# A change to a kernel

A Trainium2 kernel in raw Bass. Each change is traced through the code before it is run; then its result is given, and at the end why.

## The inputs

The reference program's inputs, by name, type and shape:

~~~text
x: float32 [8, 256, 64, 64]
L0_conv_w_qkv: float32 [768, 256, 1, 1]
L0_conv_w_dw: float32 [768, 1, 5, 5]
L0_conv_w_pw: float32 [768, 8, 1, 1]
L0_conv_w_proj: float32 [256, 512, 1, 1]
L0_conv_bn_gamma: float32 [256]
L0_conv_bn_beta: float32 [256]
L0_conv_bn_mean: float32 [256]
L0_conv_bn_var: float32 [256]
L0_ffn_gate_w: float32 [256, 8]
L0_ffn_gate_b: float32 [8]
L0_ffn_w1: float32 [8, 256, 1024]
L0_ffn_b1: float32 [8, 1024]
L0_ffn_w2: float32 [8, 1024, 256]
L0_ffn_b2: float32 [8, 256]
~~~

## The kernel

This version passes the check below. Parts that the changes do not touch are left out, as marked.

~~~python
import concourse.bass as bass
from concourse import mybir
from contextlib import ExitStack
B, CH, HW = 8, 256, 64
NTOK = HW * HW
KC = CH // 128
TILE = 512
NT = NTOK // TILE
BLK = 4
POS = BLK * BLK
NB = HW // BLK
GRID = NB + 1
GG = GRID * GRID
NGRID = POS * GG
NTRT = -(-NGRID // 128)
# ... lines 16 to 19 left out
NE, CAP, FF = 8, 5120, 1024
FT = FF // 128
NSLOT = NE * CAP
TOKENS = B * NTOK
QUADS = TOKENS // TILE
NSB = CAP // TILE
FMAX = 3.4028234663852886e38
# ... lines 27 to 33 stand in the diff
class Ring:
    def __init__(self, size, keys):
        self.size, self.at = size, {k: (n % size, n // size) for n, k in enumerate(keys)}
        assert len(keys) % size == 0
        self.per = len(keys) // size
    def __getitem__(self, key):
        return self.at[key]
def nothing(*_):
    pass
# ... lines 43 to 48 stand in the diff
    ph["tr"](0)
    for t in range(NCHUNK):
        ph["conv"](t, 0)
        if t + 1 < NCHUNK:
            ph["qkv"](t + 1)
        ph["conv"](t, 1)
        if CHUNKS[t][0] == "k":
            ph["tr"](t + 1)
            ph["flush"](t)
        if CHUNKS[t][0] == "v":
            ph["flush"](t)
            ph["vka"](CHUNKS[t][1])
            if CHUNKS[t + 1][0] == "k":
# ... lines 62 to 84 stand in the diff
                                                if p and CHUNKS[t][0] != "q"),
               flush=lambda t: turn.append(("ct", t, 7)),
# ... lines 87 to 93 stand in the diff
    f32, u32 = mybir.dt.float32, mybir.dt.uint32
    ALU, ACT, AX = mybir.AluOpType, mybir.ActivationFunctionType, mybir.AxisListType
    G, T = psum_rings()
    with ExitStack() as ctx:
        def sb(name, shape, dt=f32):
            return ctx.enter_context(nc.sbuf_tensor(name, shape, dt))
        def sem(name):
            return ctx.enter_context(nc.semaphore(name))
        xt = [sb(f"xt{i}", [128, KC, TILE]) for i in range(2)]
        xn = sb("xn", [128, KC, NTOK])
# ... lines 104 to 108 left out
        kt = sb("kt", [128, NTRT * 128])
# ... lines 110 to 118 left out
        mean_w = sb("mean_w", [128, 128])
        eps = sb("eps", [128, 3])
        bias = sb("bias", [128, CH])
# ... lines 122 to 127 left out
        sidx = sb("sidx", [128, 4, 4], u32)
        con = sb("con", [128, NCON])
        dlog, kept, gidx = keep
        c_ = {k: con[:, a:b] for k, (a, b) in CON.items()}
        ident = c_["ident"]
# ... lines 133 to 145 stand in the diff
        zero = q0[:, 0, 0:1024]
        Gb = [ctx.enter_context(nc.psum_tensor(f"G{i}", [128, 512], f32)) for i in range(3)]
# ... lines 148 to 153 stand in the diff
        t_out = [sem(f"t_out{i}") for i in range(2)]
        v_out = [sem(f"v_out{i}") for i in range(2)]
        conv_done = sem("conv_done")
        k_full, k_out = sem("k_full"), sem("k_out")
        w_in = sem("w_in")
        setup = sem("setup")
        zset, zfill = sem("zset"), sem("zfill")
# ... lines 161 to 167 stand in the diff
        qe_out = [sem(f"qe_out{i}") for i in range(4)]
        rec_done = sem("rec_done")
        y1_out = [sem(f"y1_out{i}") for i in range(2)]
        var_done, sd_done, tn_done = sem("var_done"), sem("sd_done"), sem("tn_done")
        oh_done, sidx_done = sem("oh_done"), sem("sidx_done")
        sc_out = [sem(f"sc_out{i}") for i in range(4)]
# ... lines 174 to 177 left out
        XT = Ring(2, [("ln", u) for u in range(NT)] + [("proj", u) for u in range(NT)])
        def full(eng, b, key):
            bank, n = G[key]
            eng.wait_ge(g_full[bank], b * G.per + n + 1)
            return Gb[bank], g_out[bank]
        def tfull(eng, b, key):
            bank, n = T[key]
            eng.wait_ge(t_full[bank], b * T.per + n + 1)
            return Tb[bank], t_out[bank]
        def emptied(eng, b, key):
            bank, n = G[key]
            hold(eng, g_out[bank], b * G.per + n + 2)
        def grid_ready(eng, b, t_):
            for w in (NT - 3, NT - 2, NT - 1):
# ... lines 192 to 197 stand in the diff
            px, j0 = (2, 0) if pair == 0 else (0, 1)
            return grid[:, py, px:px + 2, i0:i0 + NB, j0:j0 + NB]
        block = ctx.enter_context(nc.Block())
        @block.sync
        def _(sp):
            loads = [(con[:, :], D["con"]), (wq[:, :, :, :], D["wq"]), (wp[:, :, :], D["wp"]), (pwt[:, :, :, :], D["pw"]),
                     (gate[:, :, :], D["gate_w"]), (gate_b[:, :], D["gate_b"].to_broadcast([128, NE]))]
            loads += [(bnr[:, i, :], D[k].to_broadcast([128, CH])) for i, k in
                      enumerate(("bn_gamma", "bn_beta", "bn_mean", "bn_var"))]
            for dst, src in loads:
                sp.dma_start(dst, src).then_inc(w_in, 16)
# ... lines 209 to 225 stand in the diff
                    if t_ < 2:
                        hold(sp, toep_done, b * 96 + 1)
                    else:
                        hold(sp, toep_done, b * 96 + 16 * (t_ - 1) + 1)
                    sp.dma_start(dwt[:, t_ % 2, :, :], D["dw"][t_, :, :, :]).then_inc(dwt_in[t_ % 2], 16)
# ... lines 231 to 279 left out
        def _(pool):
            for first in [*begin_at_1, k_out, toep_done, carried]:
                pool.sem_inc(first, 1)
            for i, first in enumerate(sc_out):
                pool.dma_start(prime[:, 6 + i, :], D["gate_b"].to_broadcast([128, NE])).then_inc(first, 16)
            nc.gpsimd.memset(zero, 0.0).then_inc(zset, 1)
            nc.gpsimd.memset(grid[:, :, :, :, :], 0.0).then_inc(setup, 1)
            nc.gpsimd.memset(ones[:, :], 1.0).then_inc(setup, 1)
            nc.gpsimd.memset(mean_w[:, :], 1.0 / CH).then_inc(setup, 1)
            nc.gpsimd.memset(dn[:, :, :], 0.0).then_inc(setup, 1)
            nc.gpsimd.memset(vt[:, :, :, 128:129], 1.0).then_inc(setup, 1)
            nc.gpsimd.memset(eps[:, 0:1], 1e-6).then_inc(setup, 1)
            nc.gpsimd.memset(eps[:, 1:2], 1e-5).then_inc(setup, 1)
            nc.gpsimd.memset(eps[:, 2:3], 1e-15).then_inc(setup, 1)
            hold(pool, w_in, 160)
            hold(pool, zfill, 16 * (NSLOT // 512))
            with pool.Fori(0, B) as b:
                for t_ in range(NCHUNK):
                    hold(pool, dwt_in[t_ % 2], b * 48 + 16 * (t_ // 2) + 16)
                    for g in range(NG):
                        n = NG * t_ + g
                        hold(pool, conv_done, b * 96 + n + 13)
                        nc.gpsimd.tensor_tensor(
# ... lines 303 to 305 left out
                            ALU.mult).then_inc(toep_done, 1)
                for u in range(NT):
                    hold(pool, sidx_done, b * 8 + u + 1)
                    for j in range(4):
                        nc.gpsimd.indirect_dma_start(
                            out=D["slots"], out_offset=bass.IndirectOffsetOnAxis(ap=sidx[:, u % 4, j:j + 1], axis=0),
                            in_=tn[u % 4][:, j, :], in_offset=None,
                            bounds_check=NSLOT - 1, oob_is_err=False).then_inc(sc_out[u % 4], 16)
# ... lines 314 to 316 left out
        def _(pe):
            def bank(b, key):
                i, n = G[key]
                pe.wait_ge(g_out[i], b * G.per + n + 1)
                return Gb[i], g_full[i]
            def tbank(b, key):
                i, n = T[key]
                pe.wait_ge(t_out[i], b * T.per + n + 1)
                return Tb[i], t_full[i]
            mm = nc.tensor.matmul
            pe.sem_inc(conv_done, 16)
# ... lines 328 to 349 stand in the diff
                            pe.wait_ge(ci_in[g], b * 96 + 16 * t_)
                    for w in range(NT):
                        o, done = bank(b, ("qkv", t_, w))
                        for k in range(KC):
                            last = mm(o[:, :], wq[:, k, t_, :], xn[:, k, w * TILE:(w + 1) * TILE],
                                      start=k == 0, stop=k == 1)
                        last.then_inc(done, 1)
                def tr(t_):
                    kind, h = CHUNKS[t_]
                    grid_ready(pe, b, t_)
                    def own_vk(m4):
                        i, n = T[("tr", t_, m4)]
                        pe.wait_ge(t_out[i], b * T.per + n + 2)
                        for j, m, n_ in tiles_of(m4):
                            last = mm(Kb[:, 0:129], ktn[0:n_, m, :], vt[0:n_, m4 % 2, j, :], start=m == 0, stop=m == NTRT - 1)
                        if m4 == NTR - 1:
                            last.then_inc(k_full, 1)
# ... lines 367 to 369 left out
                    for m4 in range(NTR):
                        o, done = tbank(b, ("tr", t_, m4))
                        for j, m, n_ in tiles_of(m4):
                            last = nc.tensor.transpose(o[0:n_, 128 * j:128 * j + 128], flat[:, 128 * m:128 * m + n_], ident)
                        last.then_inc(done, 1)
# ... lines 375 to 378 left out
                def conv(t_, half):
                    for g in range(8 * half, 8 * half + 8):
# ... lines 381 to 384 left out
                        if g % 2 == 0:
                            pe.wait_ge(v_out[i], b * 24 + n // 4 + 1)
                        o = Vb[i]
                        at = 256 * (g % 2)
                        for q in range(4):
                            y, x = q // 2, q % 2
                            last = mm(o[:, at:at + 256], toep[:, n % 4, q, :], conv_in[:, g, y:y + NB, x:x + NB],
                                      start=q == 0, stop=q == 3)
                        last.then_inc(conv_done, 1)
                        if g % 2 and g > 1 and CHUNKS[t_][0] != "q":
                            turn_conv(t_, g // 2 - 1)
                def turn_conv(t_, p):
                    n = NG * t_ + 2 * p
                    pe.wait_ge(v_out[(n // 2) % 2], b * 24 + n // 4 + 2)
                    o, done = tbank(b, ("ct", t_, p))
                    for i in range(4):
                        last = nc.tensor.transpose(o[:, 128 * i:128 * i + 128],
                                                   qe[:, (2 * p + i // 2) % 4, 128 * (i % 2):128 * (i % 2) + 128], ident)
                    last.then_inc(done, 1)
                def vka(h):
                    pe.wait_ge(k_out, b * 4 + 2 * h + 2)
                    for p in (6, 7):
                        i, n = T[("ct", 2 * h + 1, p)]
                        pe.wait_ge(t_out[i], b * T.per + n + 2)
                    for m in range(32):
                        hf, s = m // POS, m % POS
                        last = mm(Kb[:, 0:129], kta[:, hf, s, :], vta[:, hf, s, :], start=m == 0, stop=m == 31)
                    last.then_inc(k_full, 1)
# ... lines 413 to 418 left out
                def dens(s):
                    o, done = bank(b, ("den", s))
                    for c in range(4):
                        last = mm(o[0:64, :], dn[:, c, :], tile_of(c, s), start=c == 0, stop=c == 3)
                    last.then_inc(done, 1)
                def attend(s):
                    spread = c_["spread"].rearrange("p (c m) -> p c m", c=4)
                    for c in range(4):
                        o, done = bank(b, ("num", s, c))
                        mm(o[:, :], vk[:, c, :], tile_of(c, s), start=True, stop=True).then_inc(done, 1)
# ... lines 429 to 431 left out
                        mm(o[:, :], spread[0:64, c, :], den[s % 2], start=True, stop=True).then_inc(done, 1)
                def proj(s):
                    emptied(pe, b, ("inv", s, 3))
                    sl, n = XT[("proj", s)]
                    pe.wait_ge(xt_in[sl], (b * XT.per + n) * 16 + 16)
                    for i in range(2):
                        o, done = bank(b, ("proj", s, i))
                        for j in range(2):
                            at = (2 * i + j) * 128
                            oo = o[:, 256 * j:256 * j + 256]
                            for c in range(4):
                                mm(oo, ao[s % 2][:, c, at:at + 128], wp[:, c, :], start=c == 0, stop=False)
                            for k in range(KC):
# ... lines 445 to 457 stand in the diff
                        pe.wait_ge(t_out[i], b * T.per + n + 2)
                    for j in range(4):
                        for k in range(KC):
                            last = mm(o[:, NE * j:NE * j + NE], tnt[:, k, 128 * j:128 * j + 128], gate[:, k, :],
                                      start=k == 0, stop=k == 1)
                    last.then_inc(done, 1)
                def rank(s):
# ... lines 465 to 467 left out
                    mm(o[:, 0:32], c_["tri"], oh, start=True, stop=False)
                    for j in range(3):
                        for jj in range(j + 1, 4):
                            mm(o[:, NE * jj:NE * jj + NE], ones[:, :], oh[:, j, :], start=False, stop=(j == 2))
                    for j in range(4):
# ... lines 473 to 479 stand in the diff
                if kind != "q" and p:
                    turned(eng, b, t_, p - 1, mine, copy)
                if p % 2 != mine:
                    continue
                g = 2 * p
                n = NG * t_ + 2 * p
                i = (n // 2) % 2
                eng.wait_ge(conv_done, b * 96 + n + 2 + 16)
                if kind != "q" and p >= 2:
                    j, m = T[("ct", t_, p - 2)]
                    eng.wait_ge(t_full[j], b * T.per + m + 1)
                elif kind != "q" and t_ > 0 or t_ == 4 and p < 2:
                    j, m = T[("ct", t_ - 1, 6 + p)]
                    eng.wait_ge(t_full[j], b * T.per + m + 1)
                elif kind != "q":
                    for k in (g % 4, g % 4 + 1):
                        eng.wait_ge(qe_out[k], b * 128 + 16)
                else:
                    for k in (g % 4, g % 4 + 1):
                        eng.wait_ge(qe_out[k], (b * 8 + 4 * h + g // 4) * 16 + 16)
                (copy if kind == "v" else relu)(qe[:, g % 4:g % 4 + 2, :].rearrange("p g n -> p (g n)"), Vb[i][:, :], v_out[i])
# ... lines 501 to 506 stand in the diff
                d = dst[:, hf, :, 16 * p:16 * p + 16].rearrange("p s (g c) -> p g c s", g=2)
                copy(d, o[:, :].rearrange("p (g h c s) -> p g h c s", g=2, h=2, c=8)[:, :, hf, :, :], done if hf else None)
# ... lines 509 to 514 stand in the diff
            with act.Fori(0, B) as b:
                def relu(dst, src, done):
                    A(dst, src, ACT.Relu).then_inc(done, 1)
                def copy(dst, src, done):
# ... lines 519 to 538 stand in the diff
                        o, done = full(act, b, ("qkv", t_, w))
                        ins = A(grid_view(w), o[:, :].rearrange("p (x i j) -> p x i j", x=2, i=NB), ACT.Copy)
                        if kind == "q":
                            if t_ == 4 and w == 0:
                                act.wait_ge(zfill, 16 * (NSLOT // 512))
                            ins = A(qr[h][:, w * TILE:(w + 1) * TILE], o[:, :], ACT.Relu)
                        ins.then_inc(done, 1)
                def tr(t_):
# ... lines 547 to 554 left out
                def dens(s):
                    o, done = full(act, b, ("den", s))
                    if s >= 2:
                        full(act, b, ("inv", s - 2, 3))
                    A(den[s % 2], o[0:64, :], ACT.Identity, bias=eps[0:64, 2:3]).then_inc(done, 1)
                def attend(s):
                    for c in range(4):
                        if c >= 2:
                            emptied(act, b, ("inv", s, c - 2))
                        elif s:
                            emptied(act, b, ("inv", s - 1, c + 2))
                        o, done = full(act, b, ("num", s, c))
                        A(num[c % 2], o[:, :], ACT.Copy).then_inc(done, 1)
# ... lines 568 to 579 stand in the diff
            V = nc.vector
            here = [0]
            def link0(ins):
                here[0] += 1
                ins.then_inc(chain0, 1)
# ... lines 585 to 587 left out
            dve.sem_inc(bn_eps, 1)
# ... lines 589 to 592 left out
            V.tensor_tensor(bias[:, :], bnr[:, 1, :], bnr[:, 2, :], ALU.subtract).then_inc(setup, 1)
            V.tensor_tensor(wp[:, :, :], wp[:, :, :], bnr[:, 0:1, :].to_broadcast([128, 4, CH]), ALU.mult).then_inc(setup, 1)
            V.tensor_copy(carry[:, :], c_["carry0"]).then_inc(setup, 1)
            dve.wait_ge(setup, 11)
            with dve.Fori(0, B) as b:
                here = [0]
                def link(ins):
                    here[0] += 1
                    ins.then_inc(chain, 1)
                    dve.wait_ge(chain, b * LINKS + here[0])
                def relu(dst, src, done):
                    V.tensor_scalar_max(dst, src, 0.0).then_inc(done, 1)
                def copy(dst, src, done):
# ... lines 606 to 633 stand in the diff
                        o, done = full(dve, b, ("qkv", t_, w))
                        ins = V.tensor_copy(grid_view(w), o[:, :].rearrange("p (x i j) -> p x i j", x=2, i=NB))
                        if kind == "q":
                            if t_ == 4 and w == 1:
                                dve.wait_ge(zfill, 16 * (NSLOT // 512))
                            ins = V.tensor_scalar_max(qr[h][:, w * TILE:(w + 1) * TILE], o[:, :], 0.0)
                        ins.then_inc(done, 1)
                def kv(c):
                    h, conv = c % 2, c // 2
                    dve.wait_ge(k_full, b * 4 + 2 * h + conv + 1)
                    V.tensor_tensor(vk[:, c, :], Kb[:, 0:128], c_["gmask"], ALU.mult)
                    V.tensor_scalar(dn[:, c, 16 * c:16 * c + 16], c_["gm16"], Kb[:, 128:129], None, ALU.mult)\
                        .then_inc(k_out, 1)
                def tr(t_):
                    for m4 in range(1, NTR, 2):
                        o, done = tfull(dve, b, ("tr", t_, m4))
                        o = o[:, :].rearrange("p (j c) -> p j c", j=4)
                        n, rows = len(tiles_of(m4)), tiles_of(m4)[-1][2]
                        if CHUNKS[t_][0] == "k":
                            relu(ktn[0:rows, 4 * m4:4 * m4 + n, :], o[0:rows, 0:n, :], done)
                        else:
                            copy(vt[0:rows, m4 % 2, 0:n, 0:128], o[0:rows, 0:n, :], done)
# ... lines 656 to 662 stand in the diff
                    for c in range(4):
                        o, done = full(dve, b, ("inv", s, c))
                        emptied(dve, b, ("num", s, c))
                        for i in range(2):
                            src = [a.rearrange("p (q x i j) -> p q x i j", q=4, x=4, i=2)[:, :, :, i, :]
                                   for a in (num[c % 2], o[:, :])]
                            dst = ao[s % 2][:, c, 256 * i:256 * i + 256].rearrange("p (q j x) -> p q x j", q=4, x=4)
                            ins = V.tensor_tensor(dst, src[0], src[1], ALU.mult)
                        ins.then_inc(done, 1)
                def proj(s):
# ... lines 673 to 681 left out
                    for j in range(4):
                        ins = V.bn_stats(st[:, j, 0:6], y1[s % 2][:, j, :])
                    link(ins)
                    dve.nop(nofuse=True)
                    for j in range(4):
                        ins = V.bn_aggr(st[:, j, 6:8], st[:, j, 0:6])
                    ins.then_inc(var_done, 1)
                    dve.wait_ge(sd_done, b * NT + s + 1)
                    link(V.reciprocal(st[:, :, 14:15], st[:, :, 8:9]))
                    dve.wait_ge(sc_out[s % 4], (b * 2 + s // 4) * 64 + 16)
                    for j in range(4):
                        ins = V.tensor_scalar(tn[s % 4][:, j, :], y1[s % 2][:, j, :], st[:, j, 6:7], st[:, j, 14:15],
                                              ALU.subtract, ALU.mult)
                    ins.then_inc(tn_done, 1)
                def logit(s):
                    o, done = full(dve, b, ("logit", s))
                    st, sm = stat[:, s % 2, :, :], small[:, s % 2, :, :]
                    oh, lg, cand = sm[:, :, 0:8], sm[:, :, 8:16], sm[:, :, 16:24]
                    d = dlog[:, bass.ds(b * 32 + 4 * s, 4), :]
                    over4 = lambda a: a.rearrange("p (o e) -> p o e", o=1).to_broadcast([128, 4, NE])
                    V.tensor_tensor(lg, o[:, 0:32].rearrange("p (j e) -> p j e", j=4), over4(gate_b[:, :]),
                                    ALU.add).then_inc(done, 1)
                    emptied(dve, b, ("logit", s))
                    link(V.tensor_reduce(st[:, :, 9:10], lg, AX.X, ALU.max))
                    link(V.tensor_tensor(d, lg, st[:, :, 9:10].to_broadcast([128, 4, NE]), ALU.subtract))
                    link(V.tensor_scalar(cand, d, 0.0, None, ALU.is_ge))
                    link(V.tensor_tensor(cand, cand, over4(c_["rev"]), ALU.mult))
                    link(V.tensor_reduce(st[:, :, 10:11], cand, AX.X, ALU.max))
                    V.tensor_tensor(oh, over4(c_["rev"]), st[:, :, 10:11].to_broadcast([128, 4, NE]),
                                    ALU.is_equal).then_inc(oh_done, 1)
                def rank(s):
# ... lines 713 to 716 left out
                    at = bass.ds(b * 32 + 4 * s, 4)
# ... lines 718 to 720 left out
                    V.tensor_tensor(carry[:, :], carry[:, :], o[:, 32:32 + NE], ALU.add).then_inc(carried, 1)
# ... lines 722 to 725 left out
                    dve.wait_ge(carried, b * NT + s + 2)
                    dve.sem_inc(done, 1)
                    kp = kept[:, at].rearrange("p (j o) -> p j o", o=1)
                    link(V.tensor_tensor(kp, st[:, :, 11:12], st[:, :, 12:13], ALU.is_le))
                    V.tensor_tensor(gidx[:, at].rearrange("p (j o) -> p j o", o=1), st[:, :, 11:12], st[:, :, 12:13], ALU.min)
# ... lines 731 to 738 stand in the diff
    f32 = mybir.dt.float32
    ALU, ACT = mybir.AluOpType, mybir.ActivationFunctionType
    PER = 2 * NSB
    with ExitStack() as ctx:
        def sb(name, shape, dt=f32):
            return ctx.enter_context(nc.sbuf_tensor(name, shape, dt))
        def sem(name):
            return ctx.enter_context(nc.semaphore(name))
# ... lines 747 to 754 left out
        ident = sb("ident2", [128, 128])
        prime = sb("prime2", [128, 2, NE])
        Rb = [ctx.enter_context(nc.psum_tensor(f"R{i}", [128, 512], f32)) for i in range(2)]
        Hb = [ctx.enter_context(nc.psum_tensor(f"H{i}", [128, 512], f32)) for i in range(4)]
        Yb = [ctx.enter_context(nc.psum_tensor(f"Y{i}", [128, 512], f32)) for i in range(2)]
# ... lines 760 to 770 left out
        def slots(ap, n):
            return ap[bass.ds(n * TILE, TILE), :].rearrange("(p j) d -> p j d", j=4)
        @block.sync
        def _(sp):
            sp.dma_start(ident[:, :], D["con"][:, CON["ident"][0]:CON["ident"][1]]).then_inc(id_in, 16)
            with sp.Fori(0, NE // 2) as ep:
                for m in range(PER):
                    par, s = m // NSB, m % 2
                    if m % NSB == 0:
                        e = bass.ds(ep * 2 + par, 1)
                        hold(sp, y_full[1], ep * PER + 1 + NSB * par)
                        sp.dma_start(w1[par][:, :, :], D["w1"][e, :, :].rearrange("o (k p) f -> p (o k) f", p=128)).then_inc(w_in[par], 16)
                        sp.dma_start(w2[par][:, :, :], D["w2"][e, :, :].rearrange("o (k p) d -> p (o k) d", p=128)).then_inc(w_in[par], 16)
                        sp.dma_start(b1[par][:, :], D["b1"][e, :, :].rearrange("o p f -> p (o f)")).then_inc(w_in[par], 16)
                        sp.dma_start(b2[par][:, :], D["b2"][e, :].to_broadcast([128, CH])).then_inc(w_in[par], 16)
                    hold(sp, r_full[1], ep * PER + m + 1)
                    sp.dma_start(rows[s][:, :, :], slots(D["slots"], ep * PER + m)).then_inc(rows_in[s], 16)
        @block.gpsimd
        def _(pool):
            for first in [*r_out, *h_out, *y_out]:
                pool.sem_inc(first, 1)
            pool.sem_inc(r_full[1], 2)
            pool.sem_inc(y_full[1], NSB + 1)
            for i in range(2):
                pool.dma_start(prime[:, i, :], D["gate_b"].to_broadcast([128, NE])).then_inc(stored[i], 16)
# ... lines 796 to 803 left out
        def _(pe):
            mm = nc.tensor.matmul
            pe.wait_ge(id_in, 16)
            with pe.Fori(0, NE // 2) as ep:
                def second(m):
# ... lines 809 to 811 left out
                    for i in range(2):
                        pe.wait_ge(y_out[i], ep * PER + m + 1)
                        for j in range(2 * i, 2 * i + 2):
                            for f in range(FT):
                                last = mm(Yb[i][:, 256 * (j % 2):256 * (j % 2) + 256], hid[s][:, f, 128 * j:128 * j + 128],
                                          w2[par][:, f, :], start=f == 0, stop=f == FT - 1)
                        last.then_inc(y_full[i], 1)
                for m in range(PER):
# ... lines 820 to 823 left out
                    for k in range(KC):
                        pe.wait_ge(r_out[k], ep * PER + m + 1)
                        for j in range(4):
                            last = nc.tensor.transpose(Rb[k][:, 128 * j:128 * j + 128], rows[s][:, j, 128 * k:128 * k + 128],
# ... lines 828 to 833 left out
                    for f in range(FT):
                        pe.wait_ge(h_out[f % 4], 2 * (ep * PER + m) + f // 4 + 1)
                        for k in range(KC):
                            last = mm(Hb[f % 4][:, :], w1[par][:, k, 128 * f:128 * f + 128], rowt[s][:, k, :],
# ... lines 838 to 870 left out
def combine(nc, keep, D, out):
# ... lines 872 to 874 left out
    with ExitStack() as ctx:
        def sb(name, shape, dt=f32):
            return ctx.enter_context(nc.sbuf_tensor(name, shape, dt))
        def sem(name):
            return ctx.enter_context(nc.semaphore(name))
# ... lines 880 to 890 left out
        ident = sb("ident3", [128, 128])
        prime = sb("prime3", [128, 2, NE])
        Pb = [ctx.enter_context(nc.psum_tensor(f"P{i}", [128, 512], f32)) for i in range(4)]
# ... lines 894 to 942 left out
        def _(pe):
            pe.wait_ge(id_in, 16)
            with pe.Fori(0, B) as b:
                for u in range(NT):
                    pe.wait_ge(z_done, b * NT + u + 1 + NS)
                    for k in range(KC):
                        i = 2 * (u % 2) + k
                        pe.wait_ge(p_out[i], b * 4 + u // 2 + 1)
                        for j in range(4):
                            last = nc.tensor.transpose(Pb[i][:, 128 * j:128 * j + 128], v[u % 2][:, j, 128 * k:128 * k + 128],
                                                       ident[:, :])
                        last.then_inc(p_full[i], 1)
        @block.scalar
        def _(act):
            A = nc.scalar.activation
            A(dlog[:, :, :], dlog[:, :, :], ACT.Exp).then_inc(exp_done, 1)
            act.wait_ge(w_done, 1)
            with act.Fori(0, B) as b:
                for u in range(NT + 1):
                    if u < NT:
# ... lines 963 to 965 left out
                        for j in range(4):
                            ins = A(v[u % 2][:, j, :], yg[s][:, j, :], ACT.Copy, scale=wgt[:, bass.ds(b * 32 + 4 * u + j, 1)])
                        ins.then_inc(v_done, 1)
                        act.wait_ge(v_done, b * NT + u + 1 + NS)
                        A(mag[u % 2][:, :, :], v[u % 2][:, :, :], ACT.Abs).then_inc(mag_done, 1)
                    if u:
# ... lines 972 to 975 left out
                        A(zt[w % 2][:, 0, :], Pb[i][:, :], ACT.Copy).then_inc(p_out[i], 1)
        @block.vector
        def _(dve):
            V = nc.vector
# ... lines 980 to 982 left out
            V.reciprocal(wgt[:, :], wgt[:, :]).then_inc(chain3, 1)
            dve.wait_ge(chain3, 2)
            V.tensor_tensor(wgt[:, :], wgt[:, :], kept[:, :], ALU.mult).then_inc(w_done, 1)
            with dve.Fori(0, B) as b:
                here = [2]
                def link(ins):
                    here[0] += 1
                    ins.then_inc(chain3, 1)
                    dve.wait_ge(chain3, b * LINKS3 + here[0])
                for u in range(NT + 1):
# ... lines 993 to 1003 left out
                        V.tensor_tensor(vv, ll, yy, ALU.add).then_inc(z_done, 1)
                    if u:
                        w = u - 1
                        i = 2 * (w % 2) + 1
                        dve.wait_ge(p_full[i], b * 4 + w // 2 + 2)
# ... lines 1009 to 1015 stand in the diff
    D["slots"] = nc.dram_tensor("slots", (NSLOT, CH), f32, kind="Internal").ap()
    D["ybuf"] = nc.dram_tensor("ybuf", (NSLOT, CH), f32, kind="Internal").ap()
    D["y1"] = nc.dram_tensor("y1", (TOKENS, CH), f32, kind="Internal").ap()
    with ExitStack() as ctx:
        keep = (ctx.enter_context(nc.sbuf_tensor("dlog", [128, TOKENS // 128, NE], f32)),
# ... lines 1021 to 1025 left out
def constants():
    import numpy as np
    con = np.zeros((128, NCON), np.float32)
    p = np.arange(128)
    con[:, slice(*CON["ident"])] = np.eye(128)
    con[:, slice(*CON["gmask"])] = p[:, None] // 8 == p[None, :] // 8
    con[:, slice(*CON["tri"])] = p[:, None] <= p[None, :]
    con[:, slice(*CON["gm16"])] = p[:, None] // 8 == np.arange(16)[None, :]
    a = CON["spread"][0]
# ... lines 1035 to 1040 stand in the diff
    import numpy as np
    ch = np.array([[24 * (16 * h + g) + 8 * "qkv".index(kind) + c for g in range(NG) for c in range(8)] for kind, h in CHUNKS])
    wq = np.asarray(w_qkv).reshape(768, CH)[ch]
    wq = wq.transpose(2, 0, 1).reshape(KC, 128, NCHUNK, 128).transpose(1, 0, 2, 3)
    wp = np.asarray(w_proj).reshape(CH, 512).T.reshape(4, 128, CH).transpose(1, 0, 2)
    pad = np.zeros((768, 11, 11), np.float32)
    pad[:, 3:8, 3:8] = np.asarray(w_dw).reshape(768, 5, 5)
    py, qa, qq = np.arange(4), np.arange(2), np.arange(4)
# ... lines 1049 to 1055 left out
    return dict(x=np.asarray(x).reshape(B, CH, NTOK), wq=wq, wp=wp, dw=dw, pw=pw, gate_w=gw,
                b1=np.asarray(b1).reshape(NE, FT, 128).transpose(0, 2, 1))
def kernel(**inputs):
# ... lines 1059 to 1071 left out
    D = {k[3:]: nc.dram_tensor(k, v.shape, mybir.dt.from_np(v.dtype), kind="ExternalInput").ap() for k, v in arrays.items()}
# ... lines 1073 to 1076 left out
~~~

## The check

Each version is built for the chip and then run in the instruction-level simulator with its race detector on. The run must end, and the outputs must be finite and agree with the reference within bounds. A version can fail by a data race, a semaphore race, a deadlock, NaN or inf, wrong values, a read of memory that it has not written, or a refusal by the build. The simulator fills memory that was never written with NaN and refuses most reads of bytes that still belong to an earlier tile.

## Change 1, to the kernel above

~~~diff
--- before.py
+++ after.py
@@ -27,7 +27,7 @@
 CON = {}
 _at = 0
 for _name, _n in (("ident", 128), ("gmask", 128), ("tri", 128), ("gm16", 16), ("spread", 4 * 128),
-                  ("carry0", NE), ("rev", NE)):
+                  ("carry0", NE), ("rev", NE), ("row7", 15)):
     CON[_name] = (_at, _at + _n)
     _at += _n
 NCON = _at
@@ -43,6 +43,23 @@
 def hold(eng, sem, value):
     eng.wait_ge(sem, value)
     eng.nop(nofuse=True)
+def layer_norm(ph):
+    for u in range(NT + 1):
+        if u < NT:
+            ph["mu"](u)
+        if u == 5:
+            ph["recip"](0)
+        if u:
+            ph["var"](u - 1)
+        if u == 4:
+            ph["root"](0)
+        if u in (6, 7):
+            for v in range(2):
+                ph["norm"](2 * (u - 6) + v)
+    ph["root"](1)
+    ph["recip"](1)
+    for u in range(4, NT):
+        ph["norm"](u)
 def image(ph):
     ph["ln"]()
     ph["qkv"](0)
@@ -62,23 +79,27 @@
                 ph["tr"](t + 1)
     ph["out"]()
     ph["den"](0)
+    ph["recip"](0)
     for s in range(NT + 3):
+        if s + 1 < NT:
+            ph["den"](s + 1)
         if s >= 3:
             ph["rank"](s - 3)
-        if s + 1 < NT:
-            ph["den"](s + 1)
+        if 2 <= s <= NT + 1:
+            ph["turn"](s - 2)
         if s < NT:
             ph["attend"](s)
+        if 2 <= s <= NT + 1:
+            ph["logit"](s - 2)
+        if s + 1 < NT:
+            ph["recip"](s + 1)
         if 1 <= s <= NT:
             ph["proj"](s - 1)
-        if 2 <= s <= NT + 1:
-            ph["logit"](s - 2)
 def psum_rings():
     main, turn = [], []
-    for u in range(NT + 1):
-        main += [("mu", u)] if u < NT else []
-        main += [("var", u - 1)] if u else []
-    image(dict(ln=nothing, out=nothing, vka=nothing,
+    layer_norm(dict(mu=lambda u: main.append(("mu", u)), norm=lambda u: main.append(("norm", u)),
+                    var=nothing, root=nothing, recip=nothing))
+    image(dict(ln=nothing, recip=nothing, out=nothing, vka=nothing,
                qkv=lambda t: main.extend(("qkv", t, w) for w in range(NT)),
                tr=lambda t: turn.extend(("tr", t, m) for m in range(NTR)),
                conv=lambda t, half: turn.extend(("ct", t, p - 1) for p in range(4 * half, 4 * half + 4)
@@ -87,7 +108,8 @@
                den=lambda s: main.append(("den", s)),
                attend=lambda s: main.extend((k, s, c) for c in range(4) for k in ("num", "inv")),
                proj=lambda s: main.extend(("proj", s, i) for i in range(2)),
-               logit=lambda s: (main.append(("logit", s)), turn.extend(("tn", s, k) for k in range(2))),
+               turn=lambda s: turn.extend(("tn", s, k) for k in range(2)),
+               logit=lambda s: main.append(("logit", s)),
                rank=lambda s: main.append(("rank", s))))
     return Ring(3, main), Ring(2, turn)
 def mixer_and_dispatch(nc, keep, D):
@@ -133,13 +155,13 @@
         ktn = kt[:, :].rearrange("p (m c) -> p m c", m=NTRT)
         vta = kt[:, 0:32 * 129].rearrange("p (h s c) -> p h s c", h=2, s=POS)
         ktf = kta[:, :, :, :].rearrange("p h s c -> p (h s c)")
-        sq = [ktf[:, i * 1024:(i + 1) * 1024].rearrange("p (k n) -> p k n", k=KC) for i in range(2)]
-        std = [ktf[:, 2048 + i * 512:2048 + (i + 1) * 512] for i in range(2)]
+        std = [kt[0:8, i * 256:(i + 1) * 256] for i in range(2)]
         den = [kt[0:64, i * 512:(i + 1) * 512] for i in range(2)]
         tnt = kt[:, 1024:2048].rearrange("p (k n) -> p k n", k=KC)
         cif = conv_in[:, :, :, :].rearrange("p g i j -> p (g i j)")
         y1 = [cif[:, i * 1024:(i + 1) * 1024].rearrange("p (j d) -> p j d", j=4) for i in range(2)]
         ao = [a.rearrange("p (c n) -> p c n", c=4) for a in (cif[:, 2048:4096], kt[:, 2048:4096])]
+        sq = [cif[:, 2048 + i * 1024:3072 + i * 1024].rearrange("p (k n) -> p k n", k=KC) for i in range(2)]
         num = [cif[:, 4096:4608], kt[:, 4096:4608]]
         tn = [ktf[:, i * 1024:(i + 1) * 1024].rearrange("p (j d) -> p j d", j=4) for i in range(4)]
         qr = [q0[:, 0, :], xn[:, 0, :], q0[:, 1, :], xn[:, 1, :]]
@@ -148,6 +170,7 @@
         Vb = [ctx.enter_context(nc.psum_tensor(f"V{i}", [128, 512], f32)) for i in range(2)]
         Tb = [ctx.enter_context(nc.psum_tensor(f"T{i}", [128, 512], f32)) for i in range(2)]
         Kb = ctx.enter_context(nc.psum_tensor("K0", [128, 512], f32))
+        Sb = [Kb, Vb[0]]
         g_full = [sem(f"g_full{i}") for i in range(3)]
         g_out = [sem(f"g_out{i}") for i in range(3)]
         t_full = [sem(f"t_full{i}") for i in range(2)]
@@ -161,7 +184,8 @@
         begin_at_1 = [*g_out, *t_out, *v_out]
         prime = sb("prime", [128, 10, NE])
         xt_in = [sem(f"xt_in{i}") for i in range(2)]
-        sq_done, xn_done = sem("sq_done"), sem("xn_done")
+        sq_done = sem("sq_done")
+        ss_done, root_done, inv_done = sem("ss_done"), sem("root_done"), sem("inv_done")
         ci_in = [sem(f"ci_in{g}") for g in range(NG)]
         dwt_in = [sem(f"dwt_in{i}") for i in range(2)]
         toep_done = sem("toep_done")
@@ -192,6 +216,8 @@
                 emptied(eng, b, ("qkv", t_, w))
         def tiles_of(m4):
             return [(j, 4 * m4 + j, min(128, NGRID - 128 * (4 * m4 + j))) for j in range(4) if 4 * m4 + j < NTRT]
+        def block_rows(u):
+            return xn[:, :, :].rearrange("p k (s n) -> p k s n", s=POS)[:, :, :, 32 * u:32 * u + 32]
         def grid_view(w):
             qy, pair = w // 2, w % 2
             py, i0 = (qy + 2) % BLK, (qy + 2) // BLK
@@ -209,17 +235,13 @@
             assert len(loads) == 10
             for i, first in enumerate([*qe_out, *y1_out]):
                 sp.dma_start(prime[:, i, :], D["gate_b"].to_broadcast([128, NE])).then_inc(first, 16)
-            hold(sp, zset, 1)
-            for i in range(NSLOT * CH // (128 * 1024)):
-                sp.dma_start(D["slots"][i * 512:(i + 1) * 512, :].rearrange("(p r) d -> p (r d)", p=128),
-                             zero).then_inc(zfill, 16)
             with sp.Fori(0, B) as b:
                 def load_x(key):
                     s, n = XT[key]
                     if key[0] == "ln" and key[1] >= 2:
-                        hold(sp, xn_done, b * NT + key[1] - 1)
+                        emptied(sp, b, ("mu", key[1] - 2))
                     if key[0] == "proj" and key[1] < 2:
-                        hold(sp, xn_done, b * NT + NT)
+                        emptied(sp, b, ("mu", NT - 2 + key[1]))
                     sp.dma_start(xt[s][:, :, :], D["x"][bass.ds(b, 1), :, key[1] * TILE:(key[1] + 1) * TILE]
                                  .rearrange("o (k p) n -> p (o k) n", p=128)).then_inc(xt_in[s], 16)
                 def load_dwt(t_):
@@ -328,22 +350,36 @@
             pe.wait_ge(w_in, 160)
             pe.wait_ge(setup, 8 + 3)
             with pe.Fori(0, B) as b:
+                def mu(u):
+                    s, n = XT[("ln", u)]
+                    pe.wait_ge(xt_in[s], (b * XT.per + n) * 16 + 16)
+                    o, done = bank(b, ("mu", u))
+                    for k in range(KC):
+                        last = mm(o[:, :], mean_w[:, :], xt[s][:, k, :], start=k == 0, stop=k == 1)
+                    last.then_inc(done, 1)
+                def var(u):
+                    pe.wait_ge(sq_done, b * NT + u + 1)
+                    if u == 4:
+                        pe.wait_ge(v_out[0], b * 24 + 1)
+                    for h in range(2):
+                        at = 7 - (2 * (u % 4) + h)
+                        for k in range(KC):
+                            last = mm(Sb[u // 4][0:8, 0:256], c_["row7"][:, at:at + 8], sq[u % 2][:, k, 256 * h:256 * h + 256],
+                                      start=u % 4 + h + k == 0, stop=u % 4 + h + k == 5)
+                    last.then_inc(ss_done, 1)
+                def norm(u):
+                    if u % 4 == 0:
+                        pe.wait_ge(inv_done, b * 2 + u // 4 + 1)
+                    o, done = bank(b, ("norm", u))
+                    for h in range(2):
+                        r = 2 * (u % 4) + h
+                        last = mm(o[:, 256 * h:256 * h + 256], ident[0:8, r:r + 1].to_broadcast([8, 128]), std[u // 4],
+                                  start=True, stop=True)
+                    last.then_inc(done, 1)
                 def ln():
-                    for u in range(NT + 1):
-                        if u < NT:
-                            s, n = XT[("ln", u)]
-                            pe.wait_ge(xt_in[s], (b * XT.per + n) * 16 + 16)
-                            o, done = bank(b, ("mu", u))
-                            for k in range(KC):
-                                last = mm(o[:, :], mean_w[:, :], xt[s][:, k, :], start=k == 0, stop=k == 1)
-                            last.then_inc(done, 1)
-                        if u:
-                            pe.wait_ge(sq_done, b * NT + u)
-                            o, done = bank(b, ("var", u - 1))
-                            for k in range(KC):
-                                last = mm(o[:, :], mean_w[:, :], sq[(u - 1) % 2][:, k, :], start=k == 0, stop=k == 1)
-                            last.then_inc(done, 1)
-                    pe.wait_ge(xn_done, b * NT + NT)
+                    layer_norm(dict(mu=mu, var=var, root=nothing, recip=nothing, norm=norm))
+                    for u in range(NT - 3, NT):
+                        emptied(pe, b, ("norm", u))
                 def qkv(t_):
                     if t_:
                         for g in range(8, NG):
@@ -445,13 +481,14 @@
                                 last = mm(oo[:, 128 * k:128 * k + 128], xt[sl][:, k, at:at + 128], ident,
                                           start=False, stop=k == 1)
                         last.then_inc(done, 1)
-                def logit(s):
+                def turn(s):
                     pe.wait_ge(tn_done, b * NT + s + 1)
                     for k in range(KC):
                         o, done = tbank(b, ("tn", s, k))
                         for j in range(4):
                             last = nc.tensor.transpose(o[:, 128 * j:128 * j + 128], tn[s % 4][:, j, 128 * k:128 * k + 128], ident)
                         last.then_inc(done, 1)
+                def logit(s):
                     o, done = bank(b, ("logit", s))
                     for k in range(KC):
                         i, n = T[("tn", s, k)]
@@ -473,7 +510,7 @@
                         last = mm(o[:, 32:32 + NE], ones[:, :], oh[:, j, :], start=j == 0, stop=j == 3)
                     last.then_inc(done, 1)
                 image(dict(ln=ln, qkv=qkv, tr=tr, conv=conv, flush=lambda t_: turn_conv(t_, 7), vka=vka, out=out,
-                           den=dens, attend=attend, proj=proj, logit=logit, rank=rank))
+                           den=dens, recip=nothing, attend=attend, proj=proj, turn=turn, logit=logit, rank=rank))
         def conv_evacuation(eng, b, t_, half, mine, relu, copy):
             kind, h = CHUNKS[t_]
             for p in range(4 * half, 4 * half + 4):
@@ -501,6 +538,9 @@
         def turned(eng, b, t_, p, mine, copy):
             if p % 2 != mine:
                 return
+            if t_ == 0 and p < 2:
+                for i in range(4):
+                    eng.wait_ge(sc_out[i], b * 128 + 16)
             o, done = tfull(eng, b, ("ct", t_, p))
             dst = kta if CHUNKS[t_][0] == "k" else vta
             for hf in range(2):
@@ -509,6 +549,10 @@
         @block.scalar
         def _(act):
             A = nc.scalar.activation
+            act.wait_ge(zset, 1)
+            for i in range(NSLOT * CH // (128 * 1024)):
+                act.dma_start(D["slots"][i * 512:(i + 1) * 512, :].rearrange("(p r) d -> p (r d)", p=128),
+                              zero).then_inc(zfill, 16)
             act.wait_ge(setup, 8)
             act.wait_ge(bn_eps, 1)
             A(bnr[:, 3, :], bnr[:, 3, :], ACT.Sqrt, bias=eps[:, 1:2]).then_inc(bn_sd, 1)
@@ -519,20 +563,16 @@
                     ins = A(dst, src, ACT.Copy)
                     if done:
                         ins.then_inc(done, 1)
+                def mu(u):
+                    emptied(act, b, ("mu", u))
+                    if u >= 2:
+                        act.wait_ge(ss_done, b * NT + u - 1)
+                    A(sq[u % 2].rearrange("p k (s n) -> p k s n", s=POS), block_rows(u), ACT.Square).then_inc(sq_done, 1)
+                def root(half):
+                    act.wait_ge(ss_done, b * NT + 4 * half + 4)
+                    A(std[half], Sb[half][0:8, 0:256], ACT.Sqrt, bias=eps[0:8, 0:1]).then_inc(root_done, 1)
                 def ln():
-                    for i in range(4):
-                        act.wait_ge(sc_out[i], b * 128 + 16)
-                    for u in range(NT + 1):
-                        if u < NT:
-                            emptied(act, b, ("mu", u))
-                            if u >= 2:
-                                full(act, b, ("var", u - 2))
-                            A(sq[u % 2], xt[u % 2][:, :, :], ACT.Square).then_inc(sq_done, 1)
-                        if u:
-                            o, done = full(act, b, ("var", u - 1))
-                            if u >= 3:
-                                act.wait_ge(xn_done, b * NT + u - 2)
-                            A(std[(u - 1) % 2], o[:, :], ACT.Sqrt, bias=eps[:, 0:1]).then_inc(done, 1)
+                    layer_norm(dict(mu=mu, var=nothing, root=root, recip=nothing, norm=nothing))
                 def qkv(t_):
                     kind, h = CHUNKS[t_]
                     for w in range(0, NT, 2):
@@ -568,12 +608,12 @@
                 def proj(s):
                     act.wait_ge(var_done, b * NT + s + 1)
                     A(stat[:, s % 2, :, 8:9], stat[:, s % 2, :, 7:8], ACT.Sqrt, bias=eps[:, 1:2]).then_inc(sd_done, 1)
-                def logit(s):
+                def turn(s):
                     for k in range(KC):
                         o, done = tfull(act, b, ("tn", s, k))
                         A(tnt[:, k, :], o[:, :], ACT.Copy).then_inc(done, 1)
                 image(dict(ln=ln, qkv=qkv, tr=tr, out=nothing, vka=nothing, den=dens, attend=attend, proj=proj,
-                           logit=logit, rank=nothing, flush=lambda t_: turned(act, b, t_, 7, 0, copy),
+                           turn=turn, logit=nothing, recip=nothing, rank=nothing, flush=lambda t_: turned(act, b, t_, 7, 0, copy),
                            conv=lambda t_, half: conv_evacuation(act, b, t_, half, 0, relu, copy)))
         @block.vector
         def _(dve):
@@ -606,28 +646,26 @@
                     ins = V.tensor_copy(dst, src)
                     if done:
                         ins.then_inc(done, 1)
+                def mu(u):
+                    s, n = XT[("ln", u)]
+                    dve.wait_ge(xt_in[s], (b * XT.per + n) * 16 + 16)
+                    o, done = full(dve, b, ("mu", u))
+                    for k in range(KC):
+                        for i in range(2):
+                            src = [a[:, 256 * i:256 * i + 256].rearrange("p (q j x) -> p q x j", q=4, x=4)
+                                   for a in (xt[s][:, k, :], o)]
+                            dst = xn[:, k, :].rearrange("p (q x i j) -> p q x i j", q=4, x=4, i=NB)
+                            ins = V.tensor_tensor(dst[:, :, :, 2 * u + i, :], src[0], src[1], ALU.subtract)
+                    ins.then_inc(done, 1)
+                def inverse(half):
+                    dve.wait_ge(root_done, b * 2 + half + 1)
+                    V.reciprocal(std[half], std[half]).then_inc(inv_done, 1)
+                def norm(u):
+                    o, done = full(dve, b, ("norm", u))
+                    V.tensor_tensor(block_rows(u), block_rows(u), o[:, :].rearrange("p (o s n) -> p o s n", o=1, s=POS)
+                                    .to_broadcast([128, KC, POS, 2 * NB]), ALU.mult).then_inc(done, 1)
                 def ln():
-                    def centre(u):
-                        s, n = XT[("ln", u)]
-                        dve.wait_ge(xt_in[s], (b * XT.per + n) * 16 + 16)
-                        o, done = full(dve, b, ("mu", u))
-                        V.tensor_tensor(xt[s][:, :, :], xt[s][:, :, :],
-                                        o[:, :].rearrange("p (o n) -> p o n", o=1).to_broadcast([128, KC, TILE]),
-                                        ALU.subtract).then_inc(done, 1)
-                    for u in range(NT + 1):
-                        if u < NT:
-                            centre(u)
-                        if u:
-                            v = u - 1
-                            emptied(dve, b, ("var", v))
-                            link(V.reciprocal(std[v % 2], std[v % 2]))
-                            for k in range(KC):
-                                for i in range(2):
-                                    src = [a[:, 256 * i:256 * i + 256].rearrange("p (q j x) -> p q x j", q=4, x=4)
-                                           for a in (xt[v % 2][:, k, :], std[v % 2])]
-                                    dst = xn[:, k, :].rearrange("p (q x i j) -> p q x i j", q=4, x=4, i=NB)
-                                    ins = V.tensor_tensor(dst[:, :, :, 2 * v + i, :], src[0], src[1], ALU.mult)
-                            ins.then_inc(xn_done, 1)
+                    layer_norm(dict(mu=mu, var=nothing, root=nothing, recip=inverse, norm=norm))
                 def qkv(t_):
                     kind, h = CHUNKS[t_]
                     for w in range(1, NT, 2):
@@ -656,7 +694,7 @@
                     if CHUNKS[t_][0] == "v":
                         kv(CHUNKS[t_][1])
                         V.memset(vta[:, :, :, 128:129], 1.0)
-                def dens(s):
+                def recip(s):
                     emptied(dve, b, ("den", s))
                     V.reciprocal(den[s % 2], den[s % 2]).then_inc(rec_done, 1)
                 def attend(s):
@@ -731,8 +769,8 @@
                     link(V.tensor_scalar(st[:, :, 13:14], kp, -float(NSLOT), float(NSLOT), ALU.mult, ALU.add))
                     V.tensor_tensor(sidx[:, s % 4, :].rearrange("p (j o) -> p j o", o=1), st[:, :, 11:12], st[:, :, 13:14],
                                     ALU.add).then_inc(sidx_done, 1)
-                image(dict(ln=ln, qkv=qkv, tr=tr, out=nothing, vka=lambda h: kv(2 + h), den=dens, attend=attend,
-                           proj=proj, logit=logit, rank=rank, flush=lambda t_: turned(dve, b, t_, 7, 1, copy),
+                image(dict(ln=ln, qkv=qkv, tr=tr, out=nothing, vka=lambda h: kv(2 + h), den=nothing, recip=recip,
+                           attend=attend, proj=proj, turn=nothing, logit=logit, rank=rank, flush=lambda t_: turned(dve, b, t_, 7, 1, copy),
                            conv=lambda t_, half: conv_evacuation(dve, b, t_, half, 1, relu, copy)))
                 assert here[0] == LINKS, here[0]
 def experts(nc, D):
@@ -1009,7 +1047,7 @@
                         dve.wait_ge(o_out[w % 2], (b * 4 + w // 2) * 16 + 16)
                         V.tensor_copy(zt[w % 2][:, 1, :], Pb[i][:, :]).then_inc(p_out[i], 1)
                 assert here[0] == 2 + LINKS3, here[0]
-LINKS = NT * 14
+LINKS = NT * 13
 LINKS3 = NT * 3
 def metaformer(nc, D, out):
     f32, u32 = mybir.dt.float32, mybir.dt.uint32
@@ -1035,6 +1073,7 @@
     for c in range(4):
         con[16 * c + p // 8, a + 128 * c + p] = 1.0
     con[:, slice(*CON["carry0"])] = np.arange(NE)[None, :] * CAP - 1
+    con[:, CON["row7"][0] + 7] = 1.0 / CH
     con[:, slice(*CON["rev"])] = NE - np.arange(NE)[None, :]
     return con
 def lay_out(x, w_qkv, w_dw, w_pw, w_proj, gate_w, b1):
~~~

### Trace

1. Hunks in order.
- `CON` gains `row7`, 15 columns; `con` grows 60 bytes per partition.
- `layer_norm` gives one phase order; `image` reorders den, rank, turn, attend, logit, recip and proj.
- `psum_rings`: `norm` keys replace `var` keys in the main ring; `tn` keys move to `turn`.
- `std` moves to `kt[0:8, 0:512]`, `sq` to `cif[:, 2048:4096]`; `Sb = [Kb, Vb[0]]`.
- Semaphores: `xn_done` goes; `ss_done`, `root_done`, `inv_done` come. `block_rows` is added.
- sync: the zero fill leaves; xt reloads wait on `mu` banks.
- tensor: `mu`, `var`, `norm`, `turn`.
- `turned`: `sc_out` waits arrive. scalar: zero fill, `mu`, `root`. vector: `mu`, `inverse`, `norm`, `recip`. `LINKS` drops to 13 per tile.

2. `row7`. Column 7 holds 1/256. The slice starts at `at = 7 - r`, so only its column r is nonzero, with r = 2*(u%4)+h. Output row r receives the mean square of that half; the other rows add 0. The group starts at 0+0+0 and stops at 3+1+1 = 5. Only these matmuls touch `Sb[u // 4]` meanwhile, so a later start does not clear their bits. The Trainium skill's PSUM page says `first_mm` clears a bank's bits on the quadrants written; that happens once per half. The sums are right.

3. Ring count. Eight `var` keys become eight `norm` keys, so the divisibility by 3 is unchanged. Main order is mu0..mu6, norm0, norm1, mu7, norm2, norm3, norm4..norm7. PE and DVE run the same function, so the evacuation order matches.

4. Layer norm trips. At u=0 PE writes mu0; DVE waits `xt_in` and `full`, then writes xn block 0 and raises g_out. ACT passes `emptied` and squares. At u=1 PE var(0) waits `sq_done >= b*8+1`. At u=2 ACT waits `ss_done >= b*8+1`, meaning var(0) has read `sq[0]`. At u=4 PE var(3) brings ss_done to b*8+4, and `root(0)` follows. At u=5 DVE `recip(0)` waits root_done b*2+1. At u=6 PE norm(0) waits inv_done b*2+1. At u=7 ACT needs ss_done b*8+6, supplied by var(5) at PE's u=6 before norm(0). After u=8, ss_done reaches b*8+8 and the second half proceeds likewise. No cycle appears.

5. Layout. `mu` writes flat address (4q+x)*256 + (2u+i)*16 + j. `block_rows(u)` takes columns 32u..32u+31 of each 256, the same addresses. `sq` stores them as s*32+n. Row r, column c stands for position 256h+c; `norm` writes it at `256*h`, and DVE reads `(o s n)` with 32 per s. The orders agree. Each pattern has at most three free dimensions, and each tensor_tensor has one PSUM input.

6. `norm` operand: `ident[0:8, r:r+1].to_broadcast([8, 128])` against `std[u // 4]` of [8, 256] copies row r to 128 partitions. Contraction sizes agree at 8, both starting at partition 0. The Trainium skill's TensorE page allows a weight column step from -1023 to 1024 for fast loads; zero is inside that range. Two starts in one bank accumulate nothing across halves, so data in the first half remains.

7. Can DVE norm(0) overwrite block 0 while ACT squares it? norm follows inv_done, then root_done, which ACT raises after squares 0..4. norm(4) follows root(1), after all squares. Ordered.

8. `Kb` reuse. Could var(0) of image b overwrite a value DVE still reads? DVE `kv(3)` reads `Kb` and writes `vk` before the attend phase on its in-order queue. PE proj later waits `emptied(pe, b, ("inv", s, 3))`, raised by DVE after kv. Thus var(0) comes later. The next own_vk write follows inv_done, hence ACT's read of `Kb`. Closed.

9. `Vb[0]`. var(4) waits `v_out[0] >= b*24+1`; the initial 1 plus 24 evacuations per image makes that the full previous image. conv comes after norm(4), hence after root(1) has read it. Closed.

10. `sq` over conv_in. The previous owner is `ao[0]`, read by PE proj(6). ACT's first square follows DVE mu0, which follows PE mu0; the skill states that matmuls complete in program order. `y1` ends at 2048 and `num[0]` starts at 4096, so neither overlaps. The later conv_in loads are in omitted lines; their grid source comes from qkv evacuation, which PE starts after var(7).

11. `std` over `kt`. `den[0]` shares it, but root(0) follows ss_done of new PE work, after all earlier `den` matmuls. Later `ktn` writers follow PE tr, after norm(7). Closed.

12. xn is overwritten earlier now. `qr[1]` and `qr[3]` are read by PE attend of the previous image; DVE mu0 waits PE mu0. xt reload u waits mu(u-2) emptied, when both PE and DVE have read it; proj slots 0 and 1 wait mu6 and mu7. Closed.

13. `sc_out`. `tn` aliases `ktf`, and kta's first writers are `turned` at chunk 0, p=0 on ACT and p=1 on DVE. Each waits all four at b*128+16: prime 16 plus 8 DMAs of 16 per image. Nothing new writes kta sooner, as `sq` and `std` have left it. Pool scatters the previous image before the new image's toep work, so no cycle.

14. Zero fill on ACT. `act.wait_ge(zset, 1)` precedes 80 DMAs on the same sequencer. The plain wait lacks hold's nop, but the skill's DMA page says a semaphore wait happens on the issuing sequencer before dispatch. Consumers still wait 16*80: Pool before scatter, ACT at w=0 and DVE at w=1 before `qr[0]` covers `zero`. Closed.

15. Attend loop at s=4. PE: den5, rank1, turn2, attend4, logit2, proj3. DVE: rank1, attend4, logit2, recip5, proj3. ACT: den5, turn2, attend4, proj3. den5's bank is that of logit1, three keys back, freed in the previous trip; rank1 takes proj(2,0)'s and num(4,0) takes proj(2,1)'s, freed by DVE proj2 then. turn2 needs tn_done from that same proj2. No wait looks forward.

16. Buffers there. ACT den5 waits `full` of inv(3,3) before overwriting `den[1]`. recip(5) precedes attend(5). ACT turn2 writes `tnt` after PE turn2, which follows PE logit1's reads; logit2 waits both `t_out` values. recip(0) stands before the loop; s=10 leaves only rank(7). Closed.

17. Links. Eight reciprocals lost `link`; 14*8-8 = 104 = 13*8. `inverse` needs no link, since PE waits inv_done before reading std.

18. Nothing found fails. The riskiest access is `sq` inside conv_in, closed by the `emptied(act, b, ("mu", u))` chain on entry; its exit relies on omitted load waits. The forecast is a pass, with some doubt for those lines and the zero-step weight operand.

Verdict before the run: it passes the check (chance of passing: 84 in 100).

### Result

The version passed the check.

## Why change 1 passed

A near version failed with a data race:

~~~text
RaceCondition: Single-core race (core 0)
READ(xn) without proper synchronization with prior op WRITE(xn) which is DVE instruction #47, but this READ is only synchronized with DVE instructions through #46.
Prior Instruction I-5298 : DVE TensorTensor wait:S[g_full2]>=R[DVE_tmp_5289] out=[dt.float32@xn_set+192:[[8192, 128], [256, 32], [1, 32]]] in=[dt.float32@xn_set+192:[[8192, 128], [256, 32], [1, 32]], dt.float32@G2_set:[[512, 128], [0, 2], [1, 512]]] op=AluOpType.mult  update:S[g_out2]++1
[cut]
~~~

From that version to this one:

~~~diff
--- before.py
+++ after.py
@@ -185,5 +185,5 @@
         prime = sb("prime", [128, 10, NE])
         xt_in = [sem(f"xt_in{i}") for i in range(2)]
-        sq_done, xn_done = sem("sq_done"), sem("xn_done")
+        sq_done = sem("sq_done")
         ss_done, root_done, inv_done = sem("ss_done"), sem("root_done"), sem("inv_done")
         ci_in = [sem(f"ci_in{g}") for g in range(NG)]
@@ -242,5 +242,5 @@
                         emptied(sp, b, ("mu", key[1] - 2))
                     if key[0] == "proj" and key[1] < 2:
-                        hold(sp, xn_done, b * NT + NT)
+                        emptied(sp, b, ("mu", NT - 2 + key[1]))
                     sp.dma_start(xt[s][:, :, :], D["x"][bass.ds(b, 1), :, key[1] * TILE:(key[1] + 1) * TILE]
                                  .rearrange("o (k p) n -> p (o k) n", p=128)).then_inc(xt_in[s], 16)
@@ -379,5 +379,6 @@
                 def ln():
                     layer_norm(dict(mu=mu, var=var, root=nothing, recip=nothing, norm=norm))
-                    pe.wait_ge(xn_done, b * NT + NT)
+                    for u in range(NT - 3, NT):
+                        emptied(pe, b, ("norm", u))
                 def qkv(t_):
                     if t_:
@@ -664,5 +665,4 @@
                     V.tensor_tensor(block_rows(u), block_rows(u), o[:, :].rearrange("p (o s n) -> p o s n", o=1, s=POS)
                                     .to_broadcast([128, KC, POS, 2 * NB]), ALU.mult).then_inc(done, 1)
-                    dve.sem_inc(xn_done, 1)
                 def ln():
                     layer_norm(dict(mu=mu, var=nothing, root=nothing, recip=inverse, norm=norm))
~~~

The easiest place to break is the first read of the normalised `xn` by `qkv`. The change removes `pe.wait_ge(xn_done, b * NT + NT)`. Its replacement is `for u in range(NT - 3, NT): emptied(pe, b, ("norm", u))`.

In the main ring, norm5, norm6 and norm7 are keys 13, 14 and 15, on G1, G2 and G0. They are the last norm on each bank. Each `g_out` increment sits on the DVE multiply itself, through `.then_inc(done, 1)`, so the three waits cover every write of `xn`.

The near version instead raised `xn_done` by `dve.sem_inc(xn_done, 1)` behind the multiply. The Trainium skill's PSUM page gives the rule: a sequencer instruction's increment can fire while the earlier engine instruction is still in flight. That is no completion signal.

The message fits. Offset 192 is 32*6, and the multiply reads G2 and raises `g_out2`, so instruction #47 is norm6. The message does not name the reader; it is likely the first `qkv` matmul. That tile's key is 16, on G1, and its bank wait covers norm5 only, which matches "only synchronized with DVE instructions through #46".

On a chip. No chip run of this version is shown, and a pass in the simulator leaves that open.

The trace in hindsight. The forecast was right, but no step examined the deciding line: the `qkv` read of `xn` after `norm`. Steps 7 and 12 followed `xn` against the squares and the old `qr` readers only, and step 18 named `sq` as riskiest.



Recounted: 80 fill DMAs, 104 links, `sc_out` at b*128+16 and the ring order all hold.

Step 10's exit rested on left-out load waits, and step 13 took chunk 0 as a non-q chunk although `CHUNKS` is not printed. For this simulator the pass settles both, and the zero-step weight operand of step 6. Step 6's fast-load range does not bear on it, since the operand is fp32 and the skill gives fast load to non-fp32 weights.

To carry over. With a bank ring, also check that the waits cover the last producer on every bank before the first read.
